# Layer-normalised gated line-convolution mixer with residual, then a routed expert layer

A Trainium2 kernel in raw Bass, and a series of changes to it. Each change is traced through the code, then its result is given.

For each of eight images the mixer loads `x` in 32 chunks of 288 columns, subtracts the channel mean into `xc`, scales by the inverse deviation, and splits the result into the bf16 pair `h_hi` and `h_lo`. PE then makes u and v line products, convolves the v lines with the tap matrices `t_hi` and `t_lo`, and transposes the gated, normalised lines, which SP stores to `z_rows` and `z_cols`. `xc`, `buf_b`, `y_f` and `buf_a` are views of one buffer, `bufs`, so the phases of an image take turns in it. The engines run their own loops over the images, and semaphores with counts that grow by a fixed number per image order them; those in `from_one` start at 1. `experts` then projects z, adds `x`, normalises, and combines eight expert matrices by router weights.

## The inputs

The reference program's inputs, by name, type and shape:

~~~text
x: float32 [8, 128, 96, 96]
L0_conv_W_in: float32 [256, 128]
L0_conv_b_in: float32 [256]
L0_conv_dw_w: float32 [128, 1, 7]
L0_conv_dw_b: float32 [128]
L0_conv_gamma: float32 [128]
L0_conv_beta: float32 [128]
L0_conv_W_out: float32 [128, 128]
L0_conv_b_out: float32 [128]
L0_ffn_router_w: float32 [128, 8]
L0_ffn_router_b: float32 [8]
L0_ffn_expert_w: float32 [8, 128, 128]
L0_ffn_expert_b: float32 [8, 128]
~~~

## The kernel

This version passes the check below. Parts that the changes do not touch are left out, as marked.

~~~python
import concourse.bass as bass
from concourse import mybir
from contextlib import ExitStack
F32 = mybir.dt.float32
BF16 = mybir.dt.bfloat16
ALU = mybir.AluOpType
ACT = mybir.ActivationFunctionType
AX = mybir.AxisListType
B, C, H, W = 8, 128, 96, 96
N = H * W
TAPS = 7
HALO = TAPS // 2
LINE = 96
WIN = LINE + 2 * HALO
KV = WIN + 1
GL = LINE // 2
NG = 4
CH = 4
NCHK = GL // CH
OCT = 8
NOCT = C // OCT
LC = 4
NLC = GL // LC
LN1 = 3 * W
NLN1 = N // LN1
RMAX = max(N // LN1, N // (4 * W))
START = 1
EPS_LNC, EPS_MIX, EPS_TOK = 1e-6, 1e-5, 1e-5
E = 8
TB = 4 * W
NTB = N // TB
TT = N // 128
TPC = TB // 128
def build(nc, x, w_in, b_in, dw_w, dw_b, gamma, beta, w_out, b_out, router_w, router_b, expert_w, expert_b, out):
    x_v = x.rearrange("b c h w -> b c (h w)")
    out_v = out.rearrange("b c h w -> b c (h w)")
    z_rows = nc.dram_tensor("z_rows", [B, C, N], F32).ap()
    z_cols = nc.dram_tensor("z_cols", [B, C, N], F32).ap()
    top = ExitStack()
    with top:
        def keep(name, shape, dt=F32):
            return top.enter_context(nc.sbuf_tensor(name, shape, dt))
# ... lines 43 to 49 left out
        psum = [top.enter_context(nc.psum_tensor(f"bank{i}", [128, 512], F32)) for i in range(4)]
        pairs = [top.enter_context(nc.psum_tensor(f"pair{i}", [128, 2, 512], F32)) for i in range(2)]
# ... lines 52 to 57 left out
    link(nc.vector.tensor_scalar(vr[:, 0, :], var, eps, None, ALU.add), 1)
    nc.vector.reciprocal(vr[:, 1, :], vr[:, 0, :]).then_inc(s_inv, 1)
    dve.wait_ge(s_sqrt, i + 1)
    link(nc.vector.tensor_tensor(vr[:, 3, :], vr[:, 2, :], vr[:, 2, :], ALU.mult), 2)
    link(nc.vector.tensor_tensor(vr[:, 3, :], vr[:, 3, :], vr[:, 0, :], ALU.mult), 3)
    link(nc.vector.tensor_scalar(vr[:, 3, :], vr[:, 3, :], -0.5, 1.5, ALU.mult, ALU.add), 4)
    nc.vector.tensor_tensor(vr[:, 3, :], vr[:, 3, :], vr[:, 2, :], ALU.mult).then_inc(s_root, 1)
def mixer(nc, g):
    x_v, z_rows, z_cols = g["x_v"], g["z_rows"], g["z_cols"]
    ident, mean_w, mhalf, var_sel = g["ident"], g["mean_w"], g["mhalf"], g["var_sel"]
    wout_hi, wout_lo, proj_b = g["wout_hi"], g["wout_lo"], g["proj_b"]
    vbank, ubank, pair = g["psum"][0:2], g["psum"][2:4], g["pairs"]
    ctx = ExitStack()
    with ctx:
        def sb(name, shape, dt=F32):
            return ctx.enter_context(nc.sbuf_tensor(name, shape, dt))
        def sem(name):
            return ctx.enter_context(nc.semaphore(name))
        t_hi = sb("t_hi", [128, LINE, 2, C], BF16)
        t_lo = sb("t_lo", [128, LINE, 2, C], BF16)
        bufs = sb("bufs", [128, 2, C, GL])
        buf_b = bufs[:, 0, :, :]
        y_f = bufs[:, 1, :, :]
        buf_a = y_f.rearrange("p c g -> p (c g)").bitcast(BF16).rearrange("p (c g t) -> p c g t", c=C, t=2)
        xc = bufs[:, :, :, :].rearrange("p s c g -> p (s c g)")[:, 0:N]
        OVER = -(-(N - C * GL) // GL)
        h_hi = sb("h_hi", [128, H + 2 * HALO, W], BF16)
        h_lo = sb("h_lo", [128, H + 2 * HALO, W], BF16)
        x_t = sb("x_t", [128, 2, LN1])
        sq = sb("sq", [128, 2, LN1])
        hf = sb("hf", [128, 2, LN1])
        sv = sb("sv", [128, 2, 2, OCT * GL])
        vr = sv[0:NLN1, :, :, :].rearrange("p a b n -> p (a b n)")[:, 0:4 * LN1].rearrange("p (k n) -> p k n", k=4)
        zt = sb("zt", [128, 2, CH * LINE])
        win_hi = sb("win_hi", [128, 2, C], BF16)
        win_lo = sb("win_lo", [128, 2, C], BF16)
        stats = sb("stats", [128, LC, 2, 6])
        st = sb("st", [128, 7, LC, 2])
        rstd = sb("rstd", [128, 2, LC, 2])
        ones3 = sb("ones3", [3, 128], BF16)
        bu3 = sb("bu3", [3, CH, C], BF16)
        negbv = sb("negbv", [1, C])
        edge = sb("edge", [1, 2, 128])
        s_load = sem("weights_loaded")
        s_pc = sem("pool_constants")
        s_dv = sem("dve_step")
        s_ac = sem("act_step")
# ... lines 105 to 107 left out
        with wctx:
            def ws(name, shape, dt=F32):
                return wctx.enter_context(nc.sbuf_tensor(name, shape, dt))
# ... lines 111 to 127 left out
            with nc.Block() as block:
                @block.sync
                def _(sp):
                    sp.dma_start(win_n[:, :, :], g["w_in"].rearrange("(s o) d -> o s d", s=2)).then_inc(s_load, 16)
                    sp.dma_start(wout_n, g["w_out"]).then_inc(s_load, 16)
                    sp.dma_start(dwn, g["dw_w"].rearrange("c a k -> c (a k)")).then_inc(s_load, 16)
                    sp.dma_start(cols[:, 0:1], g["b_in"].rearrange("(s c a) -> s c a", s=2, a=1)[1]).then_inc(s_load, 16)
                    for n, v in enumerate(("dw_b", "gamma", "beta", "b_out")):
                        sp.dma_start(cols[:, n + 1:n + 2], g[v].rearrange("(c a) -> c a", a=1)).then_inc(s_load, 16)
                    sp.dma_start(bu_row, g["b_in"].rearrange("(s c) -> s c", s=2)[0:1]).then_inc(s_load, 16)
                    sp.dma_start(bv_row, g["b_in"].rearrange("(s c) -> s c", s=2)[1:2]).then_inc(s_load, 16)
                    sp.wait_ge(s_dv, BU_PARTS)
                    for k in range(3):
                        for j in range(CH):
                            sp.dma_start(bu3[k:k + 1, j, :], bu_part[:, k, :]).then_inc(s_load, 16)
                    sp.wait_ge(s_load, 16 * (10 + 3 * CH))
                @block.gpsimd
                def _(pool):
                    step = [0]
                    def done(ins):
                        step[0] += 1
                        ins.then_inc(s_pc, 1)
                        pool.wait_ge(s_pc, step[0])
                    done(nc.gpsimd.memset(ident[:, :], 0.0))
                    done(nc.gpsimd.affine_select(out=ident[:, :], in_=ident[:, :], compare_op=ALU.not_equal, fill=1.0,
                                                 base=0, pattern=[[-1, 128]], channel_multiplier=1))
                    done(nc.gpsimd.memset(mean_w[:, :], 1.0 / C))
                    done(nc.gpsimd.memset(mhalf[:, :], -0.5))
                    done(nc.gpsimd.memset(var_sel[:, :], 0.0))
                    done(nc.gpsimd.memset(var_sel[:, RMAX - 1:RMAX], 1.0 / C))
                    done(nc.gpsimd.memset(zband, 0.0))
                    done(nc.gpsimd.affine_select(out=zband, in_=zband, compare_op=ALU.not_equal, fill=1.0,
                                                 base=LINE - 1, pattern=[[-1, LINE - 1 + KV]], channel_multiplier=1))
                    done(nc.gpsimd.memset(last, 0.0))
                    done(nc.gpsimd.memset(last[:, WIN:KV], 1.0))
                    done(nc.gpsimd.memset(ones3[:, :], 1.0))
                    done(nc.gpsimd.memset(edge[:, :, :], 0.0))
                    done(nc.gpsimd.memset(edge[:, 0, 0:HALO], 1.0))
                    done(nc.gpsimd.memset(edge[:, 1, WIN - HALO:WIN], 1.0))
                    done(nc.gpsimd.memset(h_hi[:, :, :], 0.0))
                    done(nc.gpsimd.memset(h_lo[:, :, :], 0.0))
                    done(nc.gpsimd.memset(buf_a[:, :, :, 0], 1.0))
                    done(nc.gpsimd.memset(buf_a[:, :, :, 1], 0.0))
                    assert step[0] == POOL_CONSTS
                @block.vector
                def _(dve):
# ... lines 174 to 207 left out
                    for n in range(LINE // 2):
                        dve.wait_ge(s_ac, n + 1)
                        nc.vector.tensor_tensor(
                            t_lo[0:KV, 2 * n:2 * n + 2, :, :].rearrange("p m d c -> p (m d c)"), pair[n % 2][0:KV, 0, :],
                            t_hi[0:KV, 2 * n:2 * n + 2, :, :].rearrange("p m d c -> p (m d c)"),
                            ALU.subtract).then_inc(s_ready, 1)
                    dve.wait_ge(s_ready, LINE // 2)
                @block.scalar
                def _(act):
                    for n in range(LINE // 2):
                        act.wait_ge(s_pe, 4 + n)
                        nc.scalar.activation(t_hi[0:KV, 2 * n:2 * n + 2, :, :].rearrange("p m d c -> p (m d c)"),
                                             pair[n % 2][0:KV, 0, :], ACT.Copy).then_inc(s_ac, 1)
                    act.wait_ge(s_ac, LINE // 2)
                @block.tensor
                def _(pe):
                    pe.wait_ge(s_load, 16 * 10)
                    pe.wait_ge(s_pc, POOL_CONSTS)
                    pe.wait_ge(s_dv, DVE_NATURAL)
                    for n, s in enumerate((1, 0)):
                        nc.tensor.matmul(vbank[0][:, n * C:(n + 1) * C], win_n[:, s, :], ident[:, :], start=True, stop=True)
                    nc.tensor.matmul(vbank[1][:, 0:C], wout_n, ident[:, :], start=True, stop=True)
                    nc.tensor.matmul(ubank[0][0:TAPS, 0:C], dwn, ident[:, :], start=True, stop=True)
                    nc.tensor.matmul(ubank[0][0:TAPS, C:2 * C], dwr, ident[:, :], start=True, stop=True)
                    nc.tensor.matmul(ubank[1][0:1, 0:C], tmp[:, 1:2], ident[:, :], start=True, stop=True).then_inc(s_pe, 1)
                    pe.wait_ge(s_dv, DVE_EVAC)
                    nc.tensor.matmul(vbank[0][:, 0:1], wof, cols[:, 3:4], start=True, stop=True).then_inc(s_pe, 1)
                    pe.wait_ge(s_dv, DVE_EVAC + 2)
                    nc.tensor.matmul(vbank[1][:, 0:C], mean_w[:, :], wof, start=True, stop=True).then_inc(s_pe, 1)
                    for n in range(LINE // 2):
                        if n >= 2:
                            pe.wait_ge(s_ready, n - 1)
                        for j in range(2):
                            m = 2 * n + j
                            o = pair[n % 2][0:KV, 0, j * 2 * C:(j + 1) * 2 * C]
                            nc.tensor.matmul(o, zband[:, LINE - 1 - m:LINE - 1 - m + KV], taps, start=True, stop=False)
                            mm = nc.tensor.matmul(o, last, cb_row, start=False, stop=True)
                        mm.then_inc(s_pe, 1)
        s_x = [sem(f"x_chunk_loaded_{i}") for i in range(2)]
        s_mean = sem("mean_done")
        s_xc = sem("x_centred")
        s_sq = sem("x_squared")
        s_var = sem("var_done")
        s_root = sem("image_rstd_done")
        s_inv = sem("inverse_variance_done")
        s_sqrt = sem("root_done")
        s_ln = sem("rstd_chain")
        s_bc = sem("rstd_broadcast")
        s_one = sem("bias_row_restored")
        s_hf = sem("h_done")
        s_hh = sem("h_high_done")
        s_hl = sem("h_low_done")
        s_halo = sem("halo_rows_done")
        s_v = sem("v_product_done")
        s_u = sem("u_product_done")
        s_vh = sem("v_high_done")
        s_vl = sem("v_low_done")
        s_su = sem("silu_u_done")
        s_conv = sem("conv_done")
        s_sv = sem("silu_conv_done")
        s_yf = sem("y_forward_done")
        s_yr = sem("y_reversed_done")
        s_ch = sem("dve_chain")
        s_mv = sem("variances_ready")
        s_r = sem("line_rstd_ready")
        s_sc = sem("y_forward_scaled")
        s_z = sem("z_lines_done")
        s_tr = sem("z_transposed")
        s_zt = sem("z_copied")
        s_zst = [sem(f"z_stored_{i}") for i in range(2)]
        from_one = (s_xc, s_vl, s_su, s_zt, s_var, s_yr, s_zst[0], s_zst[1], s_hl)
        UV = NG * NCHK
        CV = NG * NOCT
        with nc.Block() as block:
            @block.sync
            def _(sp):
                with sp.Fori(0, B) as i:
                    def load(n):
                        sp.wait_ge(s_xc, START + i * NLN1 + max(n - 1, 0))
                        sp.dma_start(x_t[:, n % 2, :], x_v[bass.ds(i, 1), :, n * LN1:(n + 1) * LN1].rearrange("b c n -> (b c) n")
                                     ).then_inc(s_x[n % 2], 16)
                    for n in range(NLN1):
                        load(n)
                    for k in range(UV):
                        sp.wait_ge(s_zt, START + i * UV + k + 1)
                        dst = z_rows if k < UV // 2 else z_cols
                        kk = k % (UV // 2)
                        sp.dma_start(dst[bass.ds(i, 1), :, kk * CH * LINE:(kk + 1) * CH * LINE].rearrange("b c n -> (b c) n"),
                                     zt[:, k % 2, :]).then_inc(s_zst[k % 2], 16)
                for p in range(2):
                    sp.wait_ge(s_zst[p], START + 16 * B * UV // 2)
            @block.tensor
            def _(pe):
                with pe.Fori(0, B) as i:
                    def mean(n):
                        pe.wait_ge(s_x[n % 2], i * (16 * (NLN1 // 2)) + 16 * (n // 2 + 1))
                        if n >= 2:
                            pe.wait_ge(s_xc, START + i * NLN1 + n - 1)
                        else:
                            pe.wait_ge(s_vl, START + i * UV)
                        nc.tensor.matmul(vbank[n % 2][:, 0:LN1], mean_w[:, :], x_t[:, n % 2, :], start=True, stop=True
                                         ).then_inc(s_mean, 1)
                    def var(n):
                        pe.wait_ge(s_sq, i * NLN1 + n + 1)
                        if n == 0:
                            pe.wait_ge(s_su, START + i * UV)
                        nc.tensor.matmul(ubank[0][0:NLN1, 0:LN1], var_sel[:, RMAX - 1 - n:RMAX - 1 - n + NLN1], sq[:, n % 2, :],
                                         start=(n == 0), stop=(n == NLN1 - 1)).then_inc(s_var, 1)
                    def spread(n):
                        if n >= 2:
                            pe.wait_ge(s_hf, i * NLN1 + n - 1)
                        else:
                            pe.wait_ge(s_root, i + 1)
                        nc.tensor.matmul(vbank[n % 2][:, 0:LN1], ident[0:NLN1, n:n + 1].to_broadcast([NLN1, 128]), vr[:, 3, :],
                                         start=True, stop=True).then_inc(s_bc, 1)
                    for n in range(NLN1):
                        mean(n)
                        if n >= 1:
                            var(n - 1)
# ... lines 327 to 335 left out
                    def uv(k):
# ... lines 337 to 340 left out
                        if k >= 2:
                            pe.wait_ge(s_vl, START + i * UV + k - 1)
                            pe.wait_ge(s_su, START + i * UV + k - 1)
                        else:
                            pe.wait_ge(s_hf, (i + 1) * NLN1)
                        nc.tensor.matmul(ub[0:LINE, :], ones3[:, 0:LINE], bu3[:, :, :].rearrange("p j c -> p (j c)"),
                                         start=True, stop=False, skip_group_check=True)
                        for j in range(CH):
                            o = ub[0:LINE, j * C:(j + 1) * C]
                            for n, (hh, ww) in enumerate(((h_hi, win_hi), (h_hi, win_lo), (h_lo, win_hi))):
                                mm = nc.tensor.matmul(o, window(hh, l0 + j, cols, HALO, LINE), ww[:, 1, :],
                                                      start=False, stop=(n == 2), skip_group_check=True)
                        mm.then_inc(s_u, 1)
                        for j in range(CH):
                            o = vb[0:WIN, j * C:(j + 1) * C]
# ... lines 356 to 358 left out
                                s = 0 if l0 + j == 0 else 1
                                nc.tensor.matmul(o, edge[:, s, 0:WIN], negbv[:, :], start=first[0], stop=False,
                                                 skip_group_check=True)
                                first[0] = False
                            for n, (hh, ww) in enumerate(((h_hi, win_hi), (h_hi, win_lo), (h_lo, win_hi))):
                                mm = nc.tensor.matmul(o, window(hh, l0 + j, cols, 0, WIN), ww[:, 0, :],
                                                      start=first[0], stop=(n == 2), skip_group_check=True)
                                first[0] = False
                        mm.then_inc(s_v, 1)
                    def conv(q):
                        o8 = (q % NOCT) * OCT
                        if q % NOCT == 0:
                            pe.wait_ge(s_vl, START + i * UV + (q // NOCT + 1) * NCHK)
                            pe.wait_ge(s_zt, START + i * UV + q // NOCT * NCHK)
                        if q % NOCT >= 2:
                            pe.wait_ge(s_sv, i * CV + q - 1)
                        for d in range(2):
                            for c in range(OCT):
                                o = pair[q % 2][0:LINE, d, c * GL:(c + 1) * GL]
                                ops = ((t_hi, 0), (t_lo, 0), (t_hi, 1))
                                for n, (tt, part) in enumerate(ops):
                                    mm = nc.tensor.matmul(o, tt[0:KV, :, d, o8 + c], buf_a[0:KV, o8 + c, :, part],
                                                          start=(c == 0 and n == 0), stop=(n == 2), skip_group_check=True)
                        mm.then_inc(s_conv, 1)
                    def turn(k):
                        grp, ch = divmod(k, NCHK)
                        pe.wait_ge(s_z, i * NG * NLC + grp * NLC + ch * CH // LC + 1)
                        if ch >= 2:
                            pe.wait_ge(s_zt, START + i * UV + k - 1)
                        else:
                            pe.wait_ge(s_sv, i * CV + (grp + 1) * NOCT)
                        for j in range(CH):
                            mm = nc.tensor.transpose(pair[k % 2][:, 0, j * LINE:(j + 1) * LINE],
                                                     y_f[0:LINE, :, ch * CH + j], ident[0:LINE, 0:LINE])
                        mm.then_inc(s_tr, 1)
                    pe.wait_ge(s_hl, START + (i + 1) * NLN1)
                    for k in range(NCHK):
                        uv(k)
                    for grp in range(NG):
                        for q in range(grp * NOCT, (grp + 1) * NOCT):
                            conv(q)
                        if grp == 1:
                            pe.wait_ge(s_halo, (i + 1) * 4)
                        for k in range(grp * NCHK, (grp + 1) * NCHK):
                            turn(k)
                            if grp < NG - 1:
                                uv(k + NCHK)
            @block.scalar
            def _(act):
                with act.Fori(0, B) as i:
                    def square(n):
                        act.wait_ge(s_xc, START + i * NLN1 + n + 1)
                        act.wait_ge(s_var, START + i * NLN1 + max(n - 1, 0))
                        nc.scalar.activation(sq[:, n % 2, :], xc[:, n * LN1:(n + 1) * LN1], ACT.Square).then_inc(s_sq, 1)
                    def high(n):
                        act.wait_ge(s_hf, i * NLN1 + n + 1)
                        r0 = HALO + n * (LN1 // W)
                        nc.scalar.activation(h_hi[:, r0:r0 + LN1 // W, :].rearrange("p r w -> p (r w)"), hf[:, n % 2, :],
                                             ACT.Copy).then_inc(s_hh, 1)
                    for n in range(NLN1):
                        square(n)
                    act.wait_ge(s_inv, i + 1)
                    nc.scalar.activation(vr[:, 2, :], vr[:, 1, :], ACT.Sqrt).then_inc(s_sqrt, 1)
                    for n in range(NLN1):
                        high(n)
                    def uv_out(k):
                        grp, ch = divmod(k, NCHK)
                        ls = slice(ch * CH, (ch + 1) * CH)
                        act.wait_ge(s_u, i * UV + k + 1)
                        nc.scalar.activation(buf_b[0:LINE, :, ls].rearrange("p c g -> p g c"),
                                             ubank[k % 2][0:LINE, :].rearrange("p (g c) -> p g c", g=CH), ACT.Silu
                                             ).then_inc(s_su, 1)
                        act.wait_ge(s_v, i * UV + k + 1)
                        if k == 0:
                            act.wait_ge(s_one, i + 1)
                        nc.scalar.activation(buf_a[0:WIN, :, ls, 0].rearrange("p c g -> p g c"),
                                             vbank[k % 2][0:WIN, :].rearrange("p (g c) -> p g c", g=CH), ACT.Copy
                                             ).then_inc(s_vh, 1)
                    for k in range(NCHK):
                        uv_out(k)
                    for grp in range(NG):
                        for q in range(grp * NOCT, (grp + 1) * NOCT):
                            act.wait_ge(s_conv, i * CV + q + 1)
                            act.wait_ge(s_yr, START + i * CV + max(q - 1, 0))
                            nc.scalar.activation(sv[0:LINE, q % 2, :, :], pair[q % 2][0:LINE, :, 0:OCT * GL], ACT.Silu
                                                 ).then_inc(s_sv, 1)
                        for k in range(grp * NCHK, (grp + 1) * NCHK):
                            act.wait_ge(s_tr, i * UV + k + 1)
                            act.wait_ge(s_zst[k % 2], START + i * (16 * (UV // 2)) + 16 * (k // 2))
                            nc.scalar.activation(zt[:, k % 2, :], pair[k % 2][:, 0, 0:CH * LINE], ACT.Copy).then_inc(s_zt, 1)
                            if grp < NG - 1:
                                uv_out(k + NCHK)
                        if grp == 0:
                            for h in (h_hi, h_lo):
                                nc.scalar.activation(h[:, 0:HALO, 1:W], h[:, H:H + HALO, 0:W - 1], ACT.Copy).then_inc(s_halo, 1)
                                nc.scalar.activation(h[:, H + HALO:H + 2 * HALO, 0:W - 1], h[:, HALO:2 * HALO, 1:W],
                                                     ACT.Copy).then_inc(s_halo, 1)
            @block.gpsimd
            def _(pool):
                for s in from_one:
                    pool.sem_inc(s, START)
                with pool.Fori(0, B) as i:
                    def low(n):
                        pool.wait_ge(s_hh, i * NLN1 + n + 1)
                        r0 = HALO + n * (LN1 // W)
                        o = (slice(None), slice(r0, r0 + LN1 // W), slice(None))
                        nc.gpsimd.tensor_tensor(h_lo[o].rearrange("p r w -> p (r w)"), hf[:, n % 2, :],
                                                h_hi[o].rearrange("p r w -> p (r w)"), ALU.subtract).then_inc(s_hl, 1)
                    for h in (h_hi, h_lo):
                        nc.gpsimd.memset(h[:, HALO - 1, W - HALO:W], 0.0)
                        nc.gpsimd.memset(h[:, H + HALO, 0:HALO], 0.0)
                    for n in range(NLN1):
                        low(n)
                    for grp in range(NG):
                        for q in range(grp * NOCT, (grp + 1) * NOCT):
                            o8 = (q % NOCT) * OCT
                            pool.wait_ge(s_sv, i * CV + q + 1)
                            nc.gpsimd.tensor_tensor(y_f[0:LINE, o8:o8 + OCT, :].rearrange("p c g -> p (c g)"),
                                                    buf_b[0:LINE, o8:o8 + OCT, :].rearrange("p c g -> p (c g)"),
                                                    sv[0:LINE, q % 2, 0, :], ALU.mult).then_inc(s_yf, 1)
                        for c in range(NLC):
                            pool.wait_ge(s_mv, i * NG * NLC + grp * NLC + c + 1)
                            nc.gpsimd.tensor_tensor(rstd[0:LINE, c % 2, :, :], st[0:LINE, 5 + c % 2, :, :],
                                                    mhalf[0:LINE, 0:1].unsqueeze(2).to_broadcast([LINE, LC, 2]), ALU.pow
                                                    ).then_inc(s_r, 1)
                            pool.wait_ge(s_r, i * NG * NLC + grp * NLC + c + 1)
                            y = y_f[0:LINE, :, c * LC:(c + 1) * LC]
                            nc.gpsimd.tensor_tensor(y, y, rstd[0:LINE, c % 2, :, 0].unsqueeze(1).to_broadcast([LINE, C, LC]),
                                                    ALU.mult).then_inc(s_sc, 1)
            @block.vector
            def _(dve):
                with dve.Fori(0, B) as i:
                    CHAIN = NG * NLC * CHAIN_PER_CHUNK
                    chain = [0]
                    def link(ins):
                        chain[0] += 1
                        ins.then_inc(s_ch, 1)
                        dve.wait_ge(s_ch, i * CHAIN + chain[0])
                    def centre(n):
                        dve.wait_ge(s_mean, i * NLN1 + n + 1)
                        if n == 0:
                            dve.wait_ge(s_zt, START + i * UV)
                        nc.vector.tensor_tensor(xc[:, n * LN1:(n + 1) * LN1], x_t[:, n % 2, :], vbank[n % 2][:, 0:LN1],
                                                ALU.subtract).then_inc(s_xc, 1)
                    def normal(n):
                        dve.wait_ge(s_bc, i * NLN1 + n + 1)
                        dve.wait_ge(s_hl, START + i * NLN1 + max(n - 1, 0))
                        nc.vector.tensor_tensor(hf[:, n % 2, :], xc[:, n * LN1:(n + 1) * LN1], vbank[n % 2][:, 0:LN1],
                                                ALU.mult).then_inc(s_hf, 1)
                    for n in range(NLN1):
                        centre(n)
                    dve.wait_ge(s_var, START + (i + 1) * NLN1)
                    rstd_rows(nc, dve, i, vr, ubank[0][0:NLN1, 0:LN1], EPS_LNC, s_ln, s_inv, s_sqrt, s_root)
                    for n in range(NLN1):
                        normal(n)
                    dve.wait_ge(s_hf, (i + 1) * NLN1)
                    nc.vector.memset(y_f[96:128, 0:OVER, :].rearrange("p c g -> p (c g)").bitcast(mybir.dt.uint32), 0x3F80
                                     ).then_inc(s_one, 1)
                    def v_low(k):
                        grp, ch = divmod(k, NCHK)
                        ls = slice(ch * CH, (ch + 1) * CH)
                        dve.wait_ge(s_vh, i * UV + k + 1)
                        nc.vector.tensor_tensor(buf_a[0:WIN, :, ls, 1].rearrange("p c g -> p g c"),
                                                vbank[k % 2][0:WIN, :].rearrange("p (g c) -> p g c", g=CH),
# ... lines 523 to 565 left out
CHAIN_PER_CHUNK = 4
BU_PARTS = 5
DVE_NATURAL = BU_PARTS + 1 + TAPS + 2
DVE_EVAC = DVE_NATURAL + 7
POOL_CONSTS = 18
def experts(nc, g):
# ... lines 572 to 576 left out
    with ctx:
        def sb(name, shape, dt=F32):
            return ctx.enter_context(nc.sbuf_tensor(name, shape, dt))
        def sem(name):
            return ctx.enter_context(nc.semaphore(name))
# ... lines 582 to 620 left out
        with nc.Block() as block:
            @block.sync
            def _(sp):
                sp.dma_start(ew, g["expert_w"].rearrange("e d c -> d e c")).then_inc(s_load, 16)
                sp.dma_start(rw[:, :], g["router_w"]).then_inc(s_load, 16)
                sp.dma_start(rb_row[:, :], g["router_b"].rearrange("(a e) -> a e", a=1)).then_inc(s_load, 16)
                sp.dma_start(eb_row, g["expert_b"].rearrange("(a e) c -> a (e c)", a=1)).then_inc(s_load, 16)
                sp.wait_ge(s_dv, 3 + 5)
                for k in range(3):
                    sp.dma_start(eb3[k:k + 1, :], eb_part[:, k, :]).then_inc(s_load, 16)
                sp.wait_ge(s_load, 16 * 7)
            @block.gpsimd
            def _(pool):
                nc.gpsimd.memset(ones3[:, :], 1.0).then_inc(s_pc, 1)
                nc.gpsimd.memset(ones_row[:, :], 1.0).then_inc(s_pc, 1)
                for e in range(E):
                    nc.gpsimd.memset(order[:, e:e + 1], float(E - e)).then_inc(s_pc, 1)
                pool.wait_ge(s_pc, 2 + E)
            @block.tensor
            def _(pe):
                pe.wait_ge(s_load, 16 * 4)
                pe.wait_ge(s_pc, 2 + E)
                nc.tensor.matmul(bank[0][:, 0:E], ones_row[:, :], rb_row[:, :], start=True, stop=True).then_inc(s_pe, 1)
            @block.vector
            def _(dve):
                step = [0]
                def done(ins):
                    step[0] += 1
                    ins.then_inc(s_dv, 1)
                    dve.wait_ge(s_dv, step[0])
                dve.wait_ge(s_load, 16 * 4)
                done(nc.vector.tensor_copy(ew_hi[:, :, :], ew))
                done(nc.vector.tensor_tensor(ew_lo[:, :, :], ew, ew_hi[:, :, :], ALU.subtract))
                done(nc.vector.tensor_copy(eb_part[:, 0, :], eb_row))
                done(nc.vector.tensor_tensor(eb_res, eb_row, eb_part[:, 0, :], ALU.subtract))
                done(nc.vector.tensor_copy(eb_part[:, 1, :], eb_res))
                done(nc.vector.tensor_tensor(eb_row, eb_res, eb_part[:, 1, :], ALU.subtract))
                done(nc.vector.tensor_copy(eb_part[:, 2, :], eb_row))
                done(nc.vector.tensor_copy(rw_hi[:, :], rw[:, :]))
                done(nc.vector.tensor_tensor(rw_lo[:, :], rw[:, :], rw_hi[:, :], ALU.subtract))
                dve.wait_ge(s_pe, 1)
                done(nc.vector.tensor_copy(rb[:, :], bank[0][:, 0:E]))
# ... lines 663 to 697 left out
        TPB = TT // 2
        from_one = (s_x1, s_res, s_xc, s_pj, s_var, s_hf, s_tl, s_fin, s_tr, s_st[0], s_st[1])
        with nc.Block() as block:
            @block.sync
            def _(sp):
                with sp.Fori(0, B) as i:
                    sp.wait_ge(s_hf, START + i * NTB)
                    sp.dma_start(zr[:, :], z_rows[bass.ds(i, 1), :, :].rearrange("b c n -> (b c) n")).then_inc(s_zr, 16)
                    sp.dma_start(zc[:, :, :].rearrange("p w h -> p (w h)"),
                                 z_cols[bass.ds(i, 1), :, :].rearrange("b c n -> (b c) n")).then_inc(s_zc, 16)
                    sp.wait_ge(s_res, START + i * NTB)
                    sp.dma_start(x1[:, :], x_v[bass.ds(i, 1), :, :].rearrange("b c n -> (b c) n")).then_inc(s_x, 16)
                    for n in range(NTB):
                        sp.wait_ge(s_res, START + i * NTB + n + 1)
                        sp.dma_start(out_v[bass.ds(i, 1), :, n * TB:(n + 1) * TB].rearrange("b c n -> (b c) n"),
                                     res[:, n % 2, :]).then_inc(s_st[n % 2], 16)
                for p in range(2):
                    sp.wait_ge(s_st[p], START + 16 * B * NTB // 2)
# ... lines 716 to 718 left out
            def _(pe):
                with pe.Fori(0, B) as i:
                    def project(n):
                        pe.wait_ge(s_zl, i * NTB + n + 1)
                        pe.wait_ge(s_x1, START + i * NTB + max(n - 1, 0))
                        if n == 0:
                            pe.wait_ge(s_res, START + i * NTB)
                        for k, (a, b) in enumerate(((wout_hi, z_hi), (wout_hi, z_lo), (wout_lo, z_hi))):
                            mm = nc.tensor.matmul(bank[n % 2][:, 0:TB], a[:, :], b[:, n % 2, :], start=(k == 0), stop=(k == 2))
                        mm.then_inc(s_pj, 1)
                    def mean(n):
                        pe.wait_ge(s_x1, START + i * NTB + n + 1)
                        pe.wait_ge(s_xc, START + i * NTB + n)
                        nc.tensor.matmul(bank[2][:, 0:TB], mean_w[:, :], x1[:, tb(n)], start=True, stop=True).then_inc(s_mean, 1)
                    def var(n):
                        pe.wait_ge(s_sq, i * NTB + n + 1)
                        nc.tensor.matmul(bank[3][0:NTB, 0:TB], var_sel[:, RMAX - 1 - n:RMAX - 1 - n + NTB], sq[:, n % 2, :],
                                         start=(n == 0), stop=(n == NTB - 1)).then_inc(s_var, 1)
                    def spread(n):
# ... lines 738 to 741 left out
                        nc.tensor.matmul(bank[n % 2][:, 0:TB], ident[0:NTB, n:n + 1].to_broadcast([NTB, 128]), vr[:, 3, :],
                                         start=True, stop=True).then_inc(s_bc, 1)
                    for n in range(NTB + 2):
                        if n < NTB:
# ... lines 746 to 753 left out
                    for t in range(TT):
                        ts = slice(t * 128, (t + 1) * 128)
                        o = pair[0][:, t // TPB, (t % TPB) * E:(t % TPB + 1) * E]
                        for k, (a, b) in enumerate(((tok_hi, rw_hi), (tok_hi, rw_lo), (tok_lo, rw_hi))):
                            mm = nc.tensor.matmul(o, a[:, ts], b[:, :], start=(t % TPB == 0 and k == 0), stop=(k == 2),
                                                  skip_group_check=True)
                    mm.then_inc(s_rt, 1)
                    def expert(t):
                        ts = slice(t * 128, (t + 1) * 128)
                        for half, (free, done) in enumerate(((s_acc, s_ea), (s_part, s_eb))):
# ... lines 764 to 768 left out
                            for k, (a, b) in enumerate(((tok_hi, ew_hi), (tok_hi, ew_lo), (tok_lo, ew_hi))):
                                mm = nc.tensor.matmul(o, a[:, ts], b[:, es, :].rearrange("p e c -> p (e c)"),
                                                      start=False, stop=(k == 2))
                            mm.then_inc(done, 1)
                    def turn(t):
                        pe.wait_ge(s_fin, START + i * TT + t + 1)
                        n = t // TPC
                        if t % TPC == 0:
                            if n >= 2:
                                pe.wait_ge(s_res, START + i * NTB + n - 1)
                        mm = nc.tensor.transpose(bank[n % 2][:, (t % TPC) * 128:(t % TPC + 1) * 128], fin[:, t % 2, :],
                                                 ident[:, :])
                        mm.then_inc(s_tr, 1)
                    pe.wait_ge(s_gate, i + 1)
                    for t in range(TT + 2):
# ... lines 784 to 788 left out
            def _(act):
                with act.Fori(0, B) as i:
                    def z_high(n):
                        act.wait_ge(s_za, i * NTB + n + 1)
                        act.wait_ge(s_pj, START + i * NTB + max(n - 1, 0))
                        nc.scalar.activation(z_hi[:, n % 2, :], zr[:, tb(n)], ACT.Copy).then_inc(s_zh, 1)
                    def square(n):
                        act.wait_ge(s_xc, START + i * NTB + n + 1)
                        act.wait_ge(s_var, START + i * NTB + max(n - 1, 0))
                        nc.scalar.activation(sq[:, n % 2, :], zr[:, tb(n)], ACT.Square).then_inc(s_sq, 1)
                    def high(n):
# ... lines 800 to 813 left out
                    for t in range(TT):
                        act.wait_ge(s_eb, i * TT + t + 1)
                        act.wait_ge(s_fin, START + i * TT + max(t - 1, 0))
                        for e in range(4):
                            last = nc.scalar.activation(part[:, t % 2, e, :], pair[1][:, t % 2, e * C:(e + 1) * C], ACT.Copy,
# ... lines 819 to 821 left out
            def _(pool):
                for s in from_one:
                    pool.sem_inc(s, START)
                with pool.Fori(0, B) as i:
                    def z_low(n):
                        pool.wait_ge(s_zh, i * NTB + n + 1)
                        nc.gpsimd.tensor_tensor(z_lo[:, n % 2, :], zr[:, tb(n)], z_hi[:, n % 2, :], ALU.subtract
                                                ).then_inc(s_zl, 1)
                    def low(n):
                        pool.wait_ge(s_th, i * NTB + n + 1)
                        nc.gpsimd.tensor_tensor(tok_lo[:, tb(n)], hf[:, n % 2, :], tok_hi[:, tb(n)], ALU.subtract
                                                ).then_inc(s_tl, 1)
                    for n in range(NTB):
                        z_low(n)
                    for n in range(NTB):
                        low(n)
                    for t in range(TT):
                        pool.wait_ge(s_part, i * TT + t + 1)
                        p = part[:, t % 2, :, :]
                        nc.gpsimd.tensor_tensor(p[:, 0:2, :], p[:, 0:2, :], p[:, 2:4, :], ALU.add).then_inc(s_pl, 1)
                        pool.wait_ge(s_pl, i * (2 * TT) + 2 * t + 1)
                        nc.gpsimd.tensor_tensor(p[:, 0, :], p[:, 0, :], p[:, 1, :], ALU.add).then_inc(s_pl, 1)
                        pool.wait_ge(s_pl, i * (2 * TT) + 2 * t + 2)
                        pool.wait_ge(s_acc, i * TT + t + 1)
                        pool.wait_ge(s_tr, START + i * TT + max(t - 1, 0))
                        nc.gpsimd.tensor_tensor(fin[:, t % 2, :], p[:, 0, :], acc[:, t % 2, :], ALU.add).then_inc(s_fin, 1)
            @block.vector
            def _(dve):
                with dve.Fori(0, B) as i:
# ... lines 851 to 863 left out
                    def residual(n):
                        if n == 0:
                            dve.wait_ge(s_x, i * 16 + 16)
                        dve.wait_ge(s_pj, START + i * NTB + n + 1)
                        nc.vector.scalar_tensor_tensor(out=x1[:, tb(n)], in0=bank[n % 2][:, 0:TB], scalar=proj_b[:, :],
                                                       in1=x1[:, tb(n)], op0=ALU.add, op1=ALU.add).then_inc(s_x1, 1)
                    def centre(n):
                        dve.wait_ge(s_mean, i * NTB + n + 1)
                        nc.vector.tensor_tensor(zr[:, tb(n)], x1[:, tb(n)], bank[2][:, 0:TB], ALU.subtract
                                                ).then_inc(s_xc, 1)
                    def normal(n):
                        dve.wait_ge(s_bc, i * NTB + n + 1)
                        dve.wait_ge(s_tl, START + i * NTB + max(n - 1, 0))
                        nc.vector.tensor_tensor(hf[:, n % 2, :], zr[:, tb(n)], bank[n % 2][:, 0:TB], ALU.mult).then_inc(s_hf, 1)
                    for n in range(NTB + 2):
# ... lines 879 to 906 left out
                    link(nc.vector.scalar_tensor_tensor(out=l2[:, :, :].rearrange("p t e -> p (t e)"),
                                                        in0=oh[:, :, :].rearrange("p t e -> p (t e)"), scalar=-1e30,
                                                        in1=lg[:, :, :].rearrange("p t e -> p (t e)"),
                                                        op0=ALU.mult, op1=ALU.add))
                    nc.vector.tensor_tensor(lg[:, :, :], lg[:, :, :], spread(m1), ALU.subtract).then_inc(s_ge, 1)
                    dve.wait_ge(s_ge, i + 1)
                    first_largest(l2, m1, l2)
# ... lines 914 to 937 left out
                    LAG = TPC + 3
# ... lines 939 to 944 left out
GATE_CHAIN = 1 + 5 + 1 + 5 + 1 + 3
_INS = ['x', 'L0_conv_W_in', 'L0_conv_b_in', 'L0_conv_dw_w', 'L0_conv_dw_b', 'L0_conv_gamma', 'L0_conv_beta',
        'L0_conv_W_out', 'L0_conv_b_out', 'L0_ffn_router_w', 'L0_ffn_router_b', 'L0_ffn_expert_w', 'L0_ffn_expert_b']
def kernel(**inputs):
# ... lines 949 to 954 left out
    for name in _INS:
        a = _np.ascontiguousarray(inputs[name])
        arrays[f"in_{name}"] = a
        args.append(nc.dram_tensor(f"in_{name}", a.shape, _mybir.dt.from_np(a.dtype), kind="ExternalInput").ap())
    args.append(nc.dram_tensor("out_0", (B, C, H, W), F32, kind="ExternalOutput").ap())
# ... lines 960 to 963 left out
~~~

## The check

Each version is built for the chip and then run in the instruction-level simulator with its race detector on. The run must end, and the outputs must be finite and agree with the reference within bounds. A version can fail by a data race (a PSUM bank conflict among them), a semaphore race, a deadlock, NaN or inf, wrong values, a read of memory that it has not written, or a refusal by the build. The simulator fills memory that was never written with NaN and refuses most reads of bytes that still belong to an earlier tile.

## Change 1, to the kernel above

~~~diff
--- before.py
+++ after.py
@@ -73,17 +73,18 @@
             return ctx.enter_context(nc.sbuf_tensor(name, shape, dt))
         def sem(name):
             return ctx.enter_context(nc.semaphore(name))
-        t_hi = sb("t_hi", [128, LINE, 2, C], BF16)
-        t_lo = sb("t_lo", [128, LINE, 2, C], BF16)
+        TL, HL = LINE * 2 * C, (H + 2 * HALO) * W
+        t_h = sb("t_h", [128, 2 * TL + HL], BF16)
+        t_lo = t_h[:, 0:TL].rearrange("p (m d c) -> p m d c", m=LINE, d=2)
+        t_hi = t_h[:, TL:2 * TL].rearrange("p (m d c) -> p m d c", m=LINE, d=2)
+        h_hi = t_h[:, 2 * TL:].rearrange("p (r w) -> p r w", w=W)
         bufs = sb("bufs", [128, 2, C, GL])
         buf_b = bufs[:, 0, :, :]
         y_f = bufs[:, 1, :, :]
         buf_a = y_f.rearrange("p c g -> p (c g)").bitcast(BF16).rearrange("p (c g t) -> p c g t", c=C, t=2)
         xc = bufs[:, :, :, :].rearrange("p s c g -> p (s c g)")[:, 0:N]
         OVER = -(-(N - C * GL) // GL)
-        h_hi = sb("h_hi", [128, H + 2 * HALO, W], BF16)
         h_lo = sb("h_lo", [128, H + 2 * HALO, W], BF16)
-        x_t = sb("x_t", [128, 2, LN1])
         sq = sb("sq", [128, 2, LN1])
         hf = sb("hf", [128, 2, LN1])
         sv = sb("sv", [128, 2, 2, OCT * GL])
@@ -243,7 +244,8 @@
                             nc.tensor.matmul(o, zband[:, LINE - 1 - m:LINE - 1 - m + KV], taps, start=True, stop=False)
                             mm = nc.tensor.matmul(o, last, cb_row, start=False, stop=True)
                         mm.then_inc(s_pe, 1)
-        s_x = [sem(f"x_chunk_loaded_{i}") for i in range(2)]
+        XL = 8
+        s_x = [sem(f"x_part_loaded_{n}") for n in range(XL)]
         s_mean = sem("mean_done")
         s_xc = sem("x_centred")
         s_sq = sem("x_squared")
@@ -282,12 +284,11 @@
             @block.sync
             def _(sp):
                 with sp.Fori(0, B) as i:
-                    def load(n):
-                        sp.wait_ge(s_xc, START + i * NLN1 + max(n - 1, 0))
-                        sp.dma_start(x_t[:, n % 2, :], x_v[bass.ds(i, 1), :, n * LN1:(n + 1) * LN1].rearrange("b c n -> (b c) n")
-                                     ).then_inc(s_x[n % 2], 16)
-                    for n in range(NLN1):
-                        load(n)
+                    sp.wait_ge(s_zt, START + i * UV)
+                    for n in range(XL):
+                        sp.dma_start(xc[:, n * (N // XL):(n + 1) * (N // XL)],
+                                     x_v[bass.ds(i, 1), :, n * (N // XL):(n + 1) * (N // XL)].rearrange("b c n -> (b c) n")
+                                     ).then_inc(s_x[n], 16)
                     for k in range(UV):
                         sp.wait_ge(s_zt, START + i * UV + k + 1)
                         dst = z_rows if k < UV // 2 else z_cols
@@ -300,12 +301,12 @@
             def _(pe):
                 with pe.Fori(0, B) as i:
                     def mean(n):
-                        pe.wait_ge(s_x[n % 2], i * (16 * (NLN1 // 2)) + 16 * (n // 2 + 1))
+                        pe.wait_ge(s_x[n * XL // NLN1], i * 16 + 16)
                         if n >= 2:
                             pe.wait_ge(s_xc, START + i * NLN1 + n - 1)
                         else:
                             pe.wait_ge(s_vl, START + i * UV)
-                        nc.tensor.matmul(vbank[n % 2][:, 0:LN1], mean_w[:, :], x_t[:, n % 2, :], start=True, stop=True
+                        nc.tensor.matmul(vbank[n % 2][:, 0:LN1], mean_w[:, :], xc[:, n * LN1:(n + 1) * LN1], start=True, stop=True
                                          ).then_inc(s_mean, 1)
                     def var(n):
                         pe.wait_ge(s_sq, i * NLN1 + n + 1)
@@ -395,10 +396,10 @@
                     for k in range(NCHK):
                         uv(k)
                     for grp in range(NG):
+                        if grp == 1:
+                            pe.wait_ge(s_halo, (i + 1) * 4)
                         for q in range(grp * NOCT, (grp + 1) * NOCT):
                             conv(q)
-                        if grp == 1:
-                            pe.wait_ge(s_halo, (i + 1) * 4)
                         for k in range(grp * NCHK, (grp + 1) * NCHK):
                             turn(k)
                             if grp < NG - 1:
@@ -496,10 +497,8 @@
                         dve.wait_ge(s_ch, i * CHAIN + chain[0])
                     def centre(n):
                         dve.wait_ge(s_mean, i * NLN1 + n + 1)
-                        if n == 0:
-                            dve.wait_ge(s_zt, START + i * UV)
-                        nc.vector.tensor_tensor(xc[:, n * LN1:(n + 1) * LN1], x_t[:, n % 2, :], vbank[n % 2][:, 0:LN1],
-                                                ALU.subtract).then_inc(s_xc, 1)
+                        v = xc[:, n * LN1:(n + 1) * LN1]
+                        nc.vector.tensor_tensor(v, v, vbank[n % 2][:, 0:LN1], ALU.subtract).then_inc(s_xc, 1)
                     def normal(n):
                         dve.wait_ge(s_bc, i * NLN1 + n + 1)
                         dve.wait_ge(s_hl, START + i * NLN1 + max(n - 1, 0))
~~~

This change places `t_lo`, `t_hi` and `h_hi` in one tensor `t_h`, drops `x_t`, loads `x` into `xc` in eight parts that `centre` then centres in place, and moves the `s_halo` wait ahead of `conv`. Two things are to be checked: whether the `s_zt` wait orders the loads after every earlier use of `bufs`, and whether `s_x[n * XL // NLN1]` covers all columns `mean(n)` reads.

In image i, `uv_out` and `v_low` write `bufs`, Pool forms and scales `y_f`, and `conv` and `turn` read it. `turn(36)` waits for `s_sv` of all 64 convolutions, and `turn(47)`, behind it on PE, for `s_z` at (i+1)*48, the count of finished z chunks. ACT raises `s_zt` only after copying a transposed result. The next `sp.wait_ge(s_zt, START + i * UV)` needs all 48 copies, so those uses are over before the loads begin. In image 0 it needs 1, which Pool gives by `pool.sem_inc(s, START)` behind its awaited memsets.

`N // XL` is 1152, four chunks of 288, and n*8//32 is n//4, so the columns of `mean(n)` lie wholly in that part. Each of the eight semaphores receives one DMA per image, so `i * 16 + 16` means that part has landed. `centre(n)` overwrites its chunk only after `s_mean` reports the matmul that read it.

ACT's four halo copies follow `uv_out(12)` to `uv_out(23)`, whose matmuls PE issues in group 0, so the earlier `s_halo` wait is met.

Verdict: it passes the check.

Result: the version passed the check.

## Change 2, on top of change 1

~~~diff
--- before.py
+++ after.py
@@ -301,7 +301,7 @@
             def _(pe):
                 with pe.Fori(0, B) as i:
                     def mean(n):
-                        pe.wait_ge(s_x[n * XL // NLN1], i * 16 + 16)
+                        pe.wait_ge(s_x[n % 2], i * (16 * (NLN1 // 2)) + 16 * (n // 2 + 1))
                         if n >= 2:
                             pe.wait_ge(s_xc, START + i * NLN1 + n - 1)
                         else:
@@ -375,10 +375,12 @@
                             pe.wait_ge(s_sv, i * CV + q - 1)
                         for d in range(2):
                             for c in range(OCT):
-                                o = pair[q % 2][0:LINE, d, c * GL:(c + 1) * GL]
-                                ops = ((t_hi, 0), (t_lo, 0), (t_hi, 1))
-                                for n, (tt, part) in enumerate(ops):
-                                    mm = nc.tensor.matmul(o, tt[0:KV, :, d, o8 + c], buf_a[0:KV, o8 + c, :, part],
+                                o = pair[q % 2][:, d, c * GL:(c + 1) * GL]
+                                ops = ((TL, 0), (0, 0), (TL, 1))
+                                for n, (at, part) in enumerate(ops):
+                                    at += d * C + o8 + c
+                                    mm = nc.tensor.matmul(o, t_h[0:KV, at:at + 127 * 2 * C + 1:2 * C],
+                                                          buf_a[0:KV, o8 + c, :, part],
                                                           start=(c == 0 and n == 0), stop=(n == 2), skip_group_check=True)
                         mm.then_inc(s_conv, 1)
                     def turn(k):
~~~

This change makes `mean` wait on `s_x[n % 2]` with a count that grows with `n`, and makes `conv` take 128 strided columns of `t_h` and write all partitions of `pair`. Two things are to be checked: whether the columns read past `t_lo` and `t_hi` are written and ordered against their writers, and whether the loads raise `s_x` to every count that `mean` awaits.

`TL` is 96*2*128 = 24576, and `d * C + o8 + c` is at most 255. From offset 0 the 128 columns at step 256 end at 255 + 127*256 = 32767, inside `t_hi`, filled by the setup block. From `TL` they end at 57343, inside `h_hi`, below the 58944 elements of `t_h`. PE waits for `s_hl` before group 0 and for `s_halo` before the convolutions of group 1, so these reads are ordered.

SP issues one load on each of eight semaphores, so each gains 16 per image. `mean(0)` and `mean(1)` pass with 16. `mean(2)` in image 0 waits for `s_x[0]` at 16*(2//2 + 1) = 32, and the next load on `s_x[0]` belongs to image 1. SP cannot get there: its store loop waits for `s_zt` at 2. ACT would raise that, but its `square(2)` waits for `s_xc` at 4. DVE would raise that, but `centre(2)` waits for `s_mean` at 3, which only PE's `mean(2)` raises. The circle is closed.

Verdict: it deadlocks.

Result: the version deadlocked.

~~~text
DeadlockException: Deadlock detected!
simulate(): machine quiescent with 7 timeline(s) still parked — deadlock:
  Core 0: DVE waits for PE, PE waits for SP, SP waits for ACT, ACT waits for DVE.
  The program has branches, so an instruction said to be still to come may never run.
  Core 0: DVE is stuck at I-8116 (TensorTensor, kernel.py:503): mean_done (Sem114) is 2 and must be >= 3. PE I-973 (Matmult, kernel.py:309) adds 1 on each pass of its loop, and PE is stuck in that loop at I-988; 31 more instructions would add to it.
  Core 0: PE is stuck at I-988 (RegisterAlu, just before kernel.py:309): x_part_loaded_0 (Sem106) is 16 and must be >= 32. SP I-660 (DMACopy, kernel.py:289) adds 16 on each pass of its loop, and SP is stuck in that loop at I-699.
[cut]
~~~

## Change 3, on top of change 1

~~~diff
--- before.py
+++ after.py
@@ -375,10 +375,12 @@
                             pe.wait_ge(s_sv, i * CV + q - 1)
                         for d in range(2):
                             for c in range(OCT):
-                                o = pair[q % 2][0:LINE, d, c * GL:(c + 1) * GL]
-                                ops = ((t_hi, 0), (t_lo, 0), (t_hi, 1))
-                                for n, (tt, part) in enumerate(ops):
-                                    mm = nc.tensor.matmul(o, tt[0:KV, :, d, o8 + c], buf_a[0:KV, o8 + c, :, part],
+                                o = pair[q % 2][:, d, c * GL:(c + 1) * GL]
+                                ops = ((TL, 0), (0, 0), (TL, 1))
+                                for n, (at, part) in enumerate(ops):
+                                    at += d * C + o8 + c
+                                    mm = nc.tensor.matmul(o, t_h[0:KV, at:at + 127 * 2 * C + 1:2 * C],
+                                                          buf_a[0:KV, o8 + c, :, part],
                                                           start=(c == 0 and n == 0), stop=(n == 2), skip_group_check=True)
                         mm.then_inc(s_conv, 1)
                     def turn(k):
~~~

This change makes `conv` take 128 strided columns of `t_h` as its stationary operand and write all 128 partitions of `pair`, where it took 96 before. Two things are to be checked: whether the columns read past `t_lo` and `t_hi` lie in written bytes and are ordered against the writers of `h_hi`, and whether the added partitions of `pair` leave every value read later intact.

The stationary slice starts at `at` and takes 128 elements at step 256. Elements 0 to 95 are exactly those of `t_hi` or `t_lo` for one d and channel. The other 32 reach 32767 from offset 0, inside `t_hi`, and 57343 from `TL`, inside `h_hi`; setup fills both. In an image, `high` and Pool's corner memsets precede the `s_hl` count awaited before `uv`. The halo copies follow ACT's evacuation of group 0's turns, which PE runs behind that group's convolutions, and PE waits for `s_halo` before `conv(16)`. The next image's `high` and memsets sit behind waits for all 64 `s_conv` or `s_sv` counts.

Each output partition depends on its own stationary column, so partitions 0 to 95 keep their sums, and the Silu reads `pair[q % 2][0:LINE, :, 0:OCT * GL]`. The PSUM page says a starting matmul clears the bits of its bank in every quadrant it writes, now the fourth as well. `turn` fills all 128 partitions, and a group's first `conv` waits for `s_zt` of every earlier copy, so no transposed value is overwritten unread.

Verdict: it passes the check.

Result: the version passed the check.
